# A change to a kernel

A Trainium2 kernel in raw Bass. Each change is traced through the code before it is run; then its result is given, and at the end why.

## The inputs

From the reference program:

~~~python
kernel_name = 'mk_dlrm_tower_d1_rec_r8_0fd68d'
~~~

The reference program's inputs, by name, type and shape:

~~~text
dense_ctx: float32 [512, 16]
ids: int32 [512, 32]
tbl_0: float32 [1000, 64]
tbl_1: float32 [1000, 64]
tbl_2: float32 [1000, 64]
tbl_3: float32 [12500, 64]
tbl_4: float32 [125000, 64]
tbl_5: float32 [12500, 64]
tbl_6: float32 [12500, 64]
tbl_7: float32 [1250, 64]
tbl_8: float32 [12500, 64]
tbl_9: float32 [12500, 64]
tbl_10: float32 [12500, 64]
tbl_11: float32 [12500, 64]
tbl_12: float32 [12500, 64]
tbl_13: float32 [12500, 64]
tbl_14: float32 [125000, 64]
tbl_15: float32 [1000, 64]
tbl_16: float32 [1000, 64]
tbl_17: float32 [12500, 64]
tbl_18: float32 [1250, 64]
tbl_19: float32 [12500, 64]
tbl_20: float32 [1250, 64]
tbl_21: float32 [12500, 64]
tbl_22: float32 [12500, 64]
tbl_23: float32 [1250, 64]
tbl_24: float32 [12500, 64]
tbl_25: float32 [1000, 64]
tbl_26: float32 [1000, 64]
tbl_27: float32 [1000, 64]
tbl_28: float32 [1000, 64]
tbl_29: float32 [1000, 64]
tbl_30: float32 [12500, 64]
tbl_31: float32 [12500, 64]
W_top1: float32 [512, 512]
b_top1: float32 [512]
W_top2: float32 [512, 256]
b_top2: float32 [256]
W_top3: float32 [256, 1]
L0_rec_kernel: float32 [64, 496, 64]
~~~

## The kernel

This version passes the check below. Lines that stand in the diff are not repeated here, as marked.

~~~python
import concourse.bass as bass
# ... lines 2 to 12 stand in the diff
RELU = mybir.ActivationFunctionType.Relu
P = 128
FEATURES, EMB, BATCH = 32, 64, 512
BTILES = BATCH // P
COUPLES = FEATURES // 2
# ... lines 18 to 94 stand in the diff
            return ctx.enter_context(nc.sbuf_tensor(name, shape, dt))
        def sem(name):
            return ctx.enter_context(nc.semaphore(name))
# ... lines 98 to 112 stand in the diff
        z_t = late[:, 0, :, :]
        dense_sb = late[:, 1, :, :]
        w1_sb = late[:, 2, :, :]
        b1_sb = sb("b1_sb", [P, H1T])
        w2_sb = sb("w2_sb", [P, H1T, H2])
        b2_sb = sb("b2_sb", [P, H2T])
# ... lines 119 to 134 stand in the diff
        weights_in = sem("weights_in")
        zeroed = sem("zeroed")
# ... lines 137 to 162 stand in the diff
        z_copied = sem("z_copied")
        h1_sum = sem("h1_sum")
        h1_ready = sem("h1_ready")
        h2_sum = sem("h2_sum")
        h2_ready = sem("h2_ready")
        y_sum = sem("y_sum")
        y_ready = sem("y_ready")
        y_out = sem("y_out")
        block = ctx.enter_context(nc.Block())
        @block.gpsimd
        def _(pool):
# ... lines 174 to 323 stand in the diff
                nc.scalar.activation(h1_t[:, n, :], bil[:, n // 2, n % 2, :], RELU,
                                     bias=b1_sb[:, n:n + 1]).then_inc(h1_ready, 1)
            for n in range(H2T):
                act.wait_ge(h2_sum, n + 1)
                nc.scalar.activation(h2_t[:, n, :], bil[:, 2, n, :], RELU,
                                     bias=b2_sb[:, n:n + 1]).then_inc(h2_ready, 1)
            act.wait_ge(y_sum, 1)
            nc.scalar.activation(y_sb[:, :], t_ps[:, 0:P], COPY).then_inc(y_ready, 1)
        @block.vector
        def _(dve):
            nc.vector.memset(ident[:, :], 0.0).then_inc(zeroed, 1)
            nc.vector.memset(pick[:, :], 0.0).then_inc(pick_zeroed, 1)
# ... lines 336 to 540 stand in the diff
                                 z_t[:, BLOCKS - 1, :], start=False, stop=True).then_inc(h1_sum, 1)
            for n in range(H1T):
                pe.wait_ge(h1_ready, n + 1)
                for m in range(H2T):
                    last = nc.tensor.matmul(bil[:, 2, m, :], w2_sb[:, n, m * P:(m + 1) * P], h1_t[:, n, :],
                                            start=(n == 0), stop=(n == H1T - 1))
                    if n == H1T - 1:
                        last.then_inc(h2_sum, 1)
            for m in range(H2T):
                pe.wait_ge(h2_ready, m + 1)
                for c in range(BTILES):
                    last = nc.tensor.matmul(
                        t_ps[c * STRIP:(c + 1) * STRIP, 0:P], w3_sb[:, m, :], h2_t[:, m, c * P:(c + 1) * P],
                        start=(m == 0), stop=(m == H2T - 1), tile_position=(0, c * STRIP))
            last.then_inc(y_sum, 1)
def kernel(**inputs):
    import numpy as np
    import concourse.bacc as bacc
# ... lines 559 to 595 stand in the diff
        "w1": w1_rows.transpose(1, 0, 2),
        "b1": np.asarray(inputs["b_top1"]).reshape(H1T, P).T,
        "w2": np.asarray(inputs["W_top2"]).reshape(H1T, P, H2).transpose(1, 0, 2),
        "b2": np.asarray(inputs["b_top2"]).reshape(H2T, P).T,
        "w3": w3,
    }
    nc = bacc.Bacc("TRN2", target_bir_lowering=False, num_devices=1)
    aps = {}
    for name in list(arrays):
        array = np.ascontiguousarray(arrays.pop(name))
        arrays[name + "_dram"] = array
        aps[name] = nc.dram_tensor(name + "_dram", array.shape, mybir.dt.from_np(array.dtype),
                                   kind="ExternalInput").ap()
    out = nc.dram_tensor("out_dram", (BATCH, 1), F32, kind="ExternalOutput").ap()
    build(nc, aps["ids"], aps["ids_hot"], [aps[f"tbl_{n}"] for n in ORDER], aps["kpairs"], aps["dense_rows"],
          aps["w1"], aps["b1"], aps["w2"], aps["b2"], aps["w3"], out.rearrange("(c b) o -> c (b o)", b=P))
    result = run_bass_kernel_spmd(nc, [arrays], core_ids=[0])
    return result.results[0]["out_dram"]
~~~

## The check

Each version is built for the chip and then run in the instruction-level simulator with its race detector on. The run must end, and the outputs must be finite and agree with the reference within bounds. A version can fail by a data race, a semaphore race, a deadlock, NaN or inf, wrong values, a read of memory that it has not written, or a refusal by the build. The simulator fills memory that was never written with NaN and refuses most reads of bytes that still belong to an earlier tile.

## Change 1, to the kernel above

~~~diff
--- before.py
+++ after.py
@@ -2,11 +2,9 @@
 from concourse import mybir
 from contextlib import ExitStack
 F32 = mybir.dt.float32
-F32R = mybir.dt.float32r
 I32 = mybir.dt.int32
 MULT = mybir.AluOpType.mult
 ADD = mybir.AluOpType.add
-SUB = mybir.AluOpType.subtract
 IS_EQUAL = mybir.AluOpType.is_equal
 NOT_EQUAL = mybir.AluOpType.not_equal
 COPY = mybir.ActivationFunctionType.Copy
@@ -18,77 +16,54 @@
 TABLE_ROWS = (1000, 1000, 1000, 12500, 125000, 12500, 12500, 1250, 12500, 12500, 12500, 12500, 12500, 12500,
               125000, 1000, 1000, 12500, 1250, 12500, 1250, 12500, 12500, 1250, 12500, 1000, 1000, 1000, 1000,
               1000, 12500, 12500)
-HOT_COUPLES = (0, 2)
-DUPLICATED = 4
-GATHERED = tuple(k for k in range(COUPLES) if k not in HOT_COUPLES)
-EARLY_FEATURES = [j for j in range(DUPLICATED) if j // 2 in GATHERED]
-ITEMS = [("feature", j) for j in EARLY_FEATURES] + [("couple", k) for k in GATHERED if 2 * k >= DUPLICATED]
-HOT = 2 * len(HOT_COUPLES)
+HOT = (0, 1, 3)
+GATHERED = tuple(c for c in range(COUPLES) if c not in HOT)
 HOT_ROWS = 1000
 HOT_CHUNKS = 8
 HOT_PARTS = HOT_ROWS // HOT_CHUNKS
-HOT_FEATURES = [n for n in range(FEATURES) if TABLE_ROWS[n] == HOT_ROWS][:HOT]
+HOT_SPRAYED = HOT_PARTS // 16 * 16
+HOT_FEATURES = [n for n in range(FEATURES) if TABLE_ROWS[n] == HOT_ROWS][:2 * len(HOT)]
 COLD_FEATURES = [n for n in range(FEATURES) if n not in HOT_FEATURES]
-ORDER = [HOT_FEATURES[2 * HOT_COUPLES.index(k) + h] if k in HOT_COUPLES else
-         COLD_FEATURES[2 * GATHERED.index(k) + h] for k in range(COUPLES) for h in range(2)]
-TILES = [(j, m) for j in range(1, FEATURES) for m in range((j + 1) // 2)]
-NTILES = len(TILES)
-ROUND = 4
-ROUNDS = NTILES // ROUND
-STEPS = NTILES // 2
-CHUNK = 16
-CHUNKS = NTILES // CHUNK
-CHUNK_ROUNDS = CHUNK // ROUND
-BLOCK_ROUNDS = P // (2 * ROUND)
-BLOCKS = ROUNDS // BLOCK_ROUNDS
+ORDER = [HOT_FEATURES[2 * HOT.index(c) + h] if c in HOT else COLD_FEATURES[2 * GATHERED.index(c) + h]
+         for c in range(COUPLES) for h in range(2)]
+STEPS = []
+for _c in range(COUPLES):
+    STEPS += [(_c, _m) for _m in range(_c)]
+    if _c % 2:
+        STEPS.append((_c, None))
+NSTEPS = len(STEPS)
+FIRST_STEP = [min((g for g, (c, m) in enumerate(STEPS) if c == k), default=0) for k in range(COUPLES)]
+CHUNK = 8
+CHUNKS = NSTEPS // CHUNK
+GROUP = 4
+GROUPS = NSTEPS // GROUP
+BLOCK_ROUNDS = 16
+BLOCKS = 4
+BLOCK_GROUPS = GROUPS // BLOCKS
 STRIP = 32
 PAIRS = FEATURES * (FEATURES - 1) // 2
 DENSE = 16
 H1, H2 = 512, 256
 H1T, H2T = H1 // P, H2 // P
-X_SLOTS = 4
-TABLE_SLOTS = 4
-M_SLOTS = 6
-HOT_SLOTS = 16
-K_SLOTS = 3
-PROD_SLOTS = 4
+X_SLOTS = 5
+PROD_SLOTS = 8
 BIL_SLOTS = 3
-FIRST_STEPS = 3
-AHEAD = 6
-POOL_FROM = 10
-WEIGHTS_AT = 5
-def first_tile(j):
-    return j // 2 * ((j + 1) // 2)
-def item_step(n):
-    kind, i = ITEMS[n]
-    j = i if kind == "feature" else 2 * i
-    last = i if kind == "feature" else 2 * i + 1
-    slot_free = -(-first_tile(max(0, last - M_SLOTS + 1)) // 2)
-    ahead = max(0, first_tile(j) - AHEAD) // 2
-    return max(slot_free, ahead, item_step(n - 1) + 1 if n else 0)
-def items_of(k):
-    return [n for n, (kind, i) in enumerate(ITEMS) if (i // 2 if kind == "feature" else i) == k]
-def copies_before(n):
-    return sum(kind == "couple" for kind, _ in ITEMS[:n])
-def position(f):
-    return 2 * HOT_COUPLES[f // 2] + f % 2
-def chunk_round(q):
-    return max(0, CHUNK_ROUNDS * q - 5)
-def high_round(q):
-    return max(q > 1, chunk_round(q) - 3)
-def z_row(tile, second):
-    r = tile // ROUND
-    return r // BLOCK_ROUNDS, STRIP * (tile % ROUND) + 2 * (r % BLOCK_ROUNDS) + second
+HOT_SLOTS = 8
+HOT_AT = CHUNKS - HOT_SLOTS
+WEIGHTS_AT = 10
+def arrival_step(c):
+    if c < 3:
+        return 0
+    if c == 3:
+        return 3
+    return FIRST_STEP[c] - (1 if c < 10 else 3)
+def z_row(g, t, h):
+    r = g // 2
+    return r // BLOCK_ROUNDS, STRIP * (2 * (g % 2) + t) + 2 * (r % BLOCK_ROUNDS) + h
 def build(nc, ids, ids_hot, tables, kpairs, dense_rows, w1, b1, w2, b2, w3, out):
-    items_at, chunks_at, high_at = {}, {}, {}
-    for n in range(len(ITEMS)):
-        items_at.setdefault(item_step(n), []).append(n)
-    for q in range(CHUNKS):
-        chunks_at.setdefault(chunk_round(q), []).append(q)
-        high_at.setdefault(high_round(q), []).append(q)
-    uses = [("hot", k) for k in HOT_COUPLES] + [("tiles", g) for g in range(STEPS)]
-    bil_slot = {use: n % BIL_SLOTS for n, use in enumerate(uses)}
-    before = {use: uses[n - BIL_SLOTS] for n, use in enumerate(uses) if n >= BIL_SLOTS}
+    arrivals_at = {}
+    for c in range(COUPLES):
+        arrivals_at.setdefault(arrival_step(c), []).append(c)
     ctx = ExitStack()
     with ctx:
         def sb(name, shape, dt=F32):
@@ -98,15 +73,9 @@
         ids_sb = sb("ids_sb", [P, BTILES, FEATURES], I32)
         x_rows = sb("x_rows", [P, X_SLOTS, BTILES, 2 * EMB])
         hot_row = sb("hot_row", [P, HOT_CHUNKS])
-        hot_table = sb("hot_table", [P, TABLE_SLOTS, HOT_CHUNKS, 2, EMB], F32R)
-        one_hot = sb("one_hot", [P, HOT_SLOTS - 4, BATCH], F32R)
         ident = sb("ident", [P, P])
         x_t = sb("x_t", [P, COUPLES, BATCH])
-        x_split = sb("x_split", [P, 2, 2, BATCH], F32R)
-        moving = sb("moving", [P, M_SLOTS, 2, BATCH], F32R)
-        k_raw = sb("k_raw", [P, 2, CHUNK // 2 * P])
-        k_split = sb("k_split", [P, 2, 2, CHUNK // 2 * P], F32R)
-        k_st = sb("k_st", [P, K_SLOTS, CHUNK, P], F32R)
+        k_sb = sb("k_sb", [P, CHUNKS, CHUNK * P])
         prod = sb("prod", [P, PROD_SLOTS, 2, BATCH])
         pick = sb("pick", [P, 2 * STRIP - 2])
         late = sb("late", [P, 3, BLOCKS, BATCH])
@@ -119,16 +88,13 @@
         w3_sb = sb("w3_sb", [P, H2T, STRIP])
         y_sb = sb("y_sb", [P, P])
         early = late[:, :, :, :].rearrange("p a b n -> p (a b) n")
-        hot_ids = early[:, 0:HOT, :].bitcast(I32)
-        hot_raw = early[:, HOT:2 * HOT, :].rearrange("p f (c e) -> p f c e", e=EMB)
-        one_hots = [one_hot[0:HOT_PARTS, i, :] for i in range(HOT_SLOTS - 4)] + [
-            x_split[0:HOT_PARTS, i // 2, i % 2, :] for i in range(4)]
+        hot_ids = early[:, 0:2 * len(HOT), :].bitcast(I32)
+        hot_table = early[:, 2 * len(HOT):4 * len(HOT), :].rearrange("p f (c e) -> p f c e", e=EMB)
+        one_hot = k_sb[:, HOT_AT:CHUNKS, :].rearrange("p s (f b) -> p s f b", f=2)
         h2_t = prod[:, 0, :, :]
         h1_t = prod[:, 1:3, :, :].rearrange("p a b n -> p (a b) n")
         bil = ctx.enter_context(nc.psum_tensor("bil", [P, BIL_SLOTS, 2, BATCH], F32))
         z_ps = ctx.enter_context(nc.psum_tensor("z_ps", [P, BATCH], F32))
-        def hot_bank(f):
-            return z_ps[:, :] if f == HOT - 1 else bil[:, bil_slot["hot", HOT_COUPLES[f // 2]], f % 2, :]
         t_ps = ctx.enter_context(nc.psum_tensor("t_ps", [P, BATCH], F32))
         ids_in = sem("ids_in")
         dense_in = [sem(f"dense_in{g}") for g in range(BLOCKS)]
@@ -137,26 +103,15 @@
         pick_zeroed = sem("pick_zeroed")
         ident_ready = sem("ident_ready")
         pick_ready = sem("pick_ready")
-        gathered = [[sem(f"gathered{i}_{h}") for h in range(2)] for i in range(X_SLOTS)]
+        gathered = [sem(f"gathered{i}") for i in range(X_SLOTS)]
         rows_numbered = sem("rows_numbered")
-        hot_ids_in = [sem(f"hot_ids_in{f}") for f in range(HOT)]
-        hot_raw_in = [sem(f"hot_raw_in{f}") for f in range(HOT)]
-        hot_high = sem("hot_high")
-        hot_low = sem("hot_low")
+        hot_ids_in = [sem(f"hot_ids_in{n}") for n in range(len(HOT))]
+        hot_table_in = [sem(f"hot_table_in{n}") for n in range(len(HOT))]
         hot_made = sem("hot_made")
         hot_used = sem("hot_used")
-        hot_added = sem("hot_added")
-        hot_ready = sem("hot_ready")
-        transposed = sem("transposed")
-        x_high = sem("x_high")
-        x_low = sem("x_low")
+        x_made = sem("x_made")
         x_ready = sem("x_ready")
-        x_copied = sem("x_copied")
-        k_in = [sem(f"k_in{i}") for i in range(2)]
-        k_high = sem("k_high")
-        k_low = sem("k_low")
-        k_low_late = sem("k_low_late")
-        k_placed = [sem(f"k_placed{i}") for i in range(K_SLOTS)]
+        k_in = [sem(f"k_in{q}") for q in range(CHUNKS)]
         bil_done = sem("bil_done")
         prod_done = sem("prod_done")
         summed = sem("summed")
@@ -174,150 +129,61 @@
             pool.wait_ge(zeroed, 1)
             nc.gpsimd.affine_select(out=ident[:, :], in_=ident[:, :], compare_op=NOT_EQUAL, fill=1.0,
                                     base=0, pattern=[[-1, P]], channel_multiplier=1).then_inc(ident_ready, 1)
-            nc.gpsimd.iota(hot_row[0:HOT_PARTS, :], pattern=[[1, HOT_CHUNKS]], base=0,
+            nc.gpsimd.iota(hot_row[:, :], pattern=[[1, HOT_CHUNKS]], base=0,
                            channel_multiplier=HOT_CHUNKS,
                            allow_small_or_imprecise_dtypes=True).then_inc(rows_numbered, 1)
             pool.wait_ge(ids_in, 16)
             for n, k in enumerate(GATHERED):
                 if n >= X_SLOTS:
-                    pool.wait_ge(transposed, items_of(GATHERED[n - X_SLOTS])[-1] + 1)
+                    pool.wait_ge(x_made, n - X_SLOTS + 1)
                 for half in range(2):
                     for c in range(BTILES):
                         nc.gpsimd.indirect_dma_start(
                             x_rows[:, n % X_SLOTS, c, half * EMB:(half + 1) * EMB], None, tables[2 * k + half],
                             bass.IndirectOffsetOnAxis(ap=ids_sb[:, c, 2 * k + half:2 * k + half + 1], axis=0),
-                        ).then_inc(gathered[n % X_SLOTS][half], 16)
-            for q in range(POOL_FROM, CHUNKS):
-                pool.wait_ge(k_high, q + 1)
-                nc.gpsimd.tensor_tensor(k_split[:, q % 2, 1, :], k_raw[:, q % 2, :],
-                                        k_split[:, q % 2, 0, :].bitcast(F32), SUB).then_inc(k_low_late, 1)
+                        ).then_inc(gathered[n % X_SLOTS], 16)
         @block.sync
         def _(sp):
             sp.dma_start(ids_sb[:, :, :], ids).then_inc(ids_in, 16)
-            def load_hot(f):
-                sp.dma_start(hot_ids[0:HOT_PARTS, f, :],
-                             ids_hot[f:f + 1, :].broadcast_to([HOT_PARTS, BATCH])).then_inc(hot_ids_in[f], 16)
-                sp.dma_start(hot_raw[0:HOT_PARTS, f, :, :],
-                             tables[position(f)].rearrange("(p c) e -> p c e", c=HOT_CHUNKS)).then_inc(hot_raw_in[f], 16)
-            for f in range(HOT):
-                load_hot(f)
-                if f == 1:
-                    sp.dma_start(k_raw[:, 0, :], kpairs[0, :, :]).then_inc(k_in[0], 16)
-            sp.dma_start(k_raw[:, 1, :], kpairs[1, :, :]).then_inc(k_in[1], 16)
-            half = CHUNK // 2
-            for q in range(CHUNKS):
-                if q == WEIGHTS_AT:
-                    sp.wait_ge(hot_low, HOT)
-                    sp.wait_ge(hot_made, HOT_CHUNKS * HOT)
-                if WEIGHTS_AT <= q < WEIGHTS_AT + BLOCKS:
-                    g = q - WEIGHTS_AT
+            def load_hot(n):
+                sp.dma_start(hot_ids[:, 2 * n:2 * n + 2, :],
+                             ids_hot[n:n + 1, :, :].broadcast_to([P, 2, BATCH])).then_inc(hot_ids_in[n], 16)
+                for h in range(2):
+                    rows = tables[2 * HOT[n] + h].rearrange("(p c) e -> p c e", c=HOT_CHUNKS)
+                    for first, last in ((0, HOT_SPRAYED), (HOT_SPRAYED, HOT_PARTS)):
+                        sp.dma_start(hot_table[first:last, 2 * n + h, :, :],
+                                     rows[first:last, :, :]).then_inc(hot_table_in[n], 16)
+            def load_k(q):
+                sp.dma_start(k_sb[:, q, :], kpairs[q, :, :]).then_inc(k_in[q], 16)
+            load_hot(0)
+            load_hot(1)
+            load_k(0)
+            load_hot(2)
+            for q in range(1, HOT_AT):
+                load_k(q)
+            sp.wait_ge(hot_used, HOT_CHUNKS * len(HOT))
+            for q in range(HOT_AT, CHUNKS):
+                load_k(q)
+                if q < HOT_AT + BLOCKS:
+                    g = q - HOT_AT
                     sp.dma_start(dense_sb[:, g, :], dense_rows[:, g, :]).then_inc(dense_in[g], 16)
-                elif WEIGHTS_AT + BLOCKS <= q < WEIGHTS_AT + 2 * BLOCKS:
-                    g = q - WEIGHTS_AT - BLOCKS
+                else:
+                    g = q - HOT_AT - BLOCKS
                     sp.dma_start(w1_sb[:, g, :], w1[:, g, :]).then_inc(weights_in, 16)
                     sp.dma_start(w2_sb[:, g, :], w2[:, g, :]).then_inc(weights_in, 16)
-                elif q == WEIGHTS_AT + 2 * BLOCKS:
-                    for dst, src in ((b1_sb[:, :], b1), (b2_sb[:, :], b2), (w3_sb[:, :, :], w3)):
-                        sp.dma_start(dst, src).then_inc(weights_in, 16)
-                sp.wait_ge(k_high, q + 1)
-                if q < POOL_FROM:
-                    sp.wait_ge(k_low, q + 1)
-                else:
-                    sp.wait_ge(k_low_late, q - POOL_FROM + 1)
-                if q + 2 < CHUNKS:
-                    sp.dma_start(k_raw[:, q % 2, :], kpairs[q + 2, :, :]).then_inc(k_in[q % 2], 16)
-                if q >= K_SLOTS:
-                    sp.wait_ge(bil_done, (q - K_SLOTS + 1) * CHUNK // 2)
-                for tiles in range(2):
-                    for part in range(2):
-                        sp.dma_start(
-                            k_st[part * EMB:(part + 1) * EMB, q % K_SLOTS,
-                                 tiles * half:(tiles + 1) * half, :].bitcast(F32),
-                            k_split[tiles * EMB:(tiles + 1) * EMB, q % 2, part, :].bitcast(F32).rearrange(
-                                "p (t n) -> p t n", t=half),
-                        ).then_inc(k_placed[q % K_SLOTS], 16)
+            for dst, src in ((b1_sb[:, :], b1), (b2_sb[:, :], b2), (w3_sb[:, :, :], w3)):
+                sp.dma_start(dst, src).then_inc(weights_in, 16)
             sp.wait_ge(y_ready, 1)
             sp.dma_start(out, y_sb[0:P:STRIP, :]).then_inc(y_out, 16)
             sp.wait_ge(y_out, 16)
         @block.scalar
         def _(act):
-            def split_k(q):
-                act.wait_ge(k_in[q % 2], 16 * (q // 2 + 1))
-                if q >= 2:
-                    act.wait_ge(k_placed[(q - 2) % K_SLOTS], 64 * ((q - 2) // K_SLOTS + 1))
-                nc.scalar.activation(k_split[:, q % 2, 0, :], k_raw[:, q % 2, :], COPY).then_inc(k_high, 1)
-            def split_table(f):
-                act.wait_ge(hot_raw_in[f], 16)
-                if f >= TABLE_SLOTS:
-                    act.wait_ge(hot_used, HOT_CHUNKS * (f - TABLE_SLOTS + 1))
-                nc.scalar.activation(hot_table[0:HOT_PARTS, f % TABLE_SLOTS, :, 0, :], hot_raw[0:HOT_PARTS, f, :, :],
-                                     COPY).then_inc(hot_high, 1)
-            def wait_for_slot(j):
-                last = j - M_SLOTS
-                if last >= 0 and first_tile(last + 1) > 0:
-                    act.wait_ge(bil_done, (first_tile(last + 1) - 1) // 2 + 1)
-                if last >= 0 and last // 2 in HOT_COUPLES:
-                    act.wait_ge(hot_added, 2 * HOT_COUPLES.index(last // 2) + last % 2 + 1)
-            def prepare_hot(f):
-                j = position(f)
-                act.wait_ge(hot_used, HOT_CHUNKS * (f + 1))
-                wait_for_slot(j)
-                for part in range(2):
-                    for copy in range(2):
-                        last = nc.scalar.activation(
-                            moving[copy * EMB:(copy + 1) * EMB, j % M_SLOTS, part, :],
-                            hot_bank(f)[part * EMB:(part + 1) * EMB, :], COPY)
-                last.then_inc(hot_ready, 1)
-            def prepare_feature(n):
-                j = ITEMS[n][1]
-                rows = slice(j % 2 * EMB, (j % 2 + 1) * EMB)
-                act.wait_ge(transposed, n + 1)
-                wait_for_slot(j)
-                nc.scalar.activation(moving[:, j % M_SLOTS, 0, :], t_ps[:, :], COPY).then_inc(x_high, 1)
-                act.wait_ge(x_low, n + 1)
-                nc.scalar.activation(x_t[rows, j // 2, :], t_ps[rows, :], COPY).then_inc(x_ready, 1)
-            def prepare_couple(n):
-                k = ITEMS[n][1]
-                act.wait_ge(transposed, n + 1)
-                s = n % 2
-                if n >= 2 and ITEMS[n - 2][0] == "couple":
-                    act.wait_ge(x_copied, 2 * copies_before(n - 2) + 2)
-                nc.scalar.activation(x_split[:, s, 0, :], t_ps[:, :], COPY).then_inc(x_high, 1)
-                for feature in range(2):
-                    wait_for_slot(2 * k + feature)
-                    rows = slice(feature * EMB, (feature + 1) * EMB)
-                    for part in range(2):
-                        if part == 0:
-                            act.wait_ge(x_high, n + 1)
-                        else:
-                            act.wait_ge(x_low, n + 1)
-                        for copy in range(2):
-                            last = nc.scalar.activation(
-                                moving[copy * EMB:(copy + 1) * EMB, (2 * k + feature) % M_SLOTS, part, :],
-                                x_split[rows, s, part, :].bitcast(F32), COPY)
-                    last.then_inc(x_copied, 1)
-                    if feature == 0:
-                        nc.scalar.activation(x_t[:, k, :], t_ps[:, :], COPY).then_inc(x_ready, 1)
-            split_table(0)
-            split_table(1)
-            split_k(0)
-            split_table(2)
-            split_table(3)
-            prepare_hot(0)
-            split_k(1)
-            prepare_hot(1)
-            prepare_feature(0)
-            prepare_feature(1)
-            prepare_hot(2)
-            prepare_hot(3)
-            prepare_couple(2)
-            split_k(2)
-            for g in range(FIRST_STEPS, STEPS):
-                if g % 2 == 0:
-                    for q in high_at.get(g // 2, []):
-                        split_k(q)
-                for n in items_at.get(g, []):
-                    prepare_couple(n)
+            for c in range(COUPLES):
+                if c in HOT:
+                    act.wait_ge(hot_used, HOT_CHUNKS * (HOT.index(c) + 1))
+                else:
+                    act.wait_ge(x_made, GATHERED.index(c) + 1)
+                nc.scalar.activation(x_t[:, c, :], t_ps[:, :], COPY).then_inc(x_ready, 1)
             act.wait_ge(weights_in, 16 * (2 * BLOCKS + 3))
             for n in range(H1T):
                 act.wait_ge(h1_sum, n + 1)
@@ -336,205 +202,116 @@
             dve.wait_ge(pick_zeroed, 1)
             nc.vector.memset(pick[0:EMB, STRIP - 2:STRIP - 1], 1.0)
             nc.vector.memset(pick[EMB:P, STRIP - 1:STRIP], 1.0).then_inc(pick_ready, 1)
-            def split_k(q):
-                dve.wait_ge(k_high, q + 1)
-                nc.vector.tensor_tensor(k_split[:, q % 2, 1, :], k_raw[:, q % 2, :],
-                                        k_split[:, q % 2, 0, :].bitcast(F32), SUB).then_inc(k_low, 1)
-            def split_table(f):
-                dve.wait_ge(hot_high, f + 1)
-                nc.vector.tensor_tensor(hot_table[0:HOT_PARTS, f % TABLE_SLOTS, :, 1, :],
-                                        hot_raw[0:HOT_PARTS, f, :, :],
-                                        hot_table[0:HOT_PARTS, f % TABLE_SLOTS, :, 0, :].bitcast(F32),
-                                        SUB).then_inc(hot_low, 1)
-            def match(f, first, last):
-                dve.wait_ge(hot_ids_in[f], 16)
-                for c in range(first, last):
-                    made = f * HOT_CHUNKS + c
+            def match(n):
+                dve.wait_ge(hot_ids_in[n], 16)
+                for c in range(HOT_CHUNKS):
+                    made = n * HOT_CHUNKS + c
                     if made >= HOT_SLOTS:
                         dve.wait_ge(hot_used, made - HOT_SLOTS + 1)
-                    nc.vector.tensor_scalar(one_hots[made % HOT_SLOTS], hot_ids[0:HOT_PARTS, f, :],
+                    nc.vector.tensor_scalar(one_hot[0:HOT_PARTS, made % HOT_SLOTS, :, :],
+                                            hot_ids[0:HOT_PARTS, 2 * n:2 * n + 2, :],
                                             hot_row[0:HOT_PARTS, c:c + 1], None, IS_EQUAL).then_inc(hot_made, 1)
-            def add_hot(f):
-                j = position(f)
-                rows = slice(j % 2 * EMB, (j % 2 + 1) * EMB)
-                dve.wait_ge(hot_ready, f + 1)
-                nc.vector.tensor_tensor(x_t[rows, j // 2, :], moving[EMB:P, j % M_SLOTS, 0, :].bitcast(F32),
-                                        moving[EMB:P, j % M_SLOTS, 1, :].bitcast(F32), ADD).then_inc(hot_added, 1)
-            def split_x(n):
-                kind, i = ITEMS[n]
-                dve.wait_ge(x_high, n + 1)
-                parts = moving[:, i % M_SLOTS, :, :] if kind == "feature" else x_split[:, n % 2, :, :]
-                nc.vector.tensor_tensor(parts[:, 1, :], t_ps[:, :], parts[:, 0, :].bitcast(F32),
-                                        SUB).then_inc(x_low, 1)
-            starts = {first_tile(2 * m + 2) - 1 for m in range(COUPLES)}
             def multiply(g):
+                c, m = STEPS[g]
                 dve.wait_ge(bil_done, g + 1)
                 if g >= PROD_SLOTS:
-                    dve.wait_ge(summed, (g - PROD_SLOTS) // 2 + 1)
-                for tile in (2 * g, 2 * g + 1):
-                    m = TILES[tile][1]
-                    if tile in starts:
-                        if m in GATHERED:
-                            dve.wait_ge(x_ready, items_of(m)[-1] + 1)
-                        else:
-                            dve.wait_ge(hot_added, 2 * HOT_COUPLES.index(m) + 2)
-                slot = bil_slot["tiles", g]
-                ma, mb = TILES[2 * g][1], TILES[2 * g + 1][1]
-                if mb == ma + 1:
-                    nc.vector.tensor_tensor(prod[:, g % PROD_SLOTS, :, :], bil[:, slot, :, :],
-                                            x_t[:, ma:ma + 2, :], MULT).then_inc(prod_done, 1)
-                else:
-                    nc.vector.tensor_tensor(prod[:, g % PROD_SLOTS, 0, :], bil[:, slot, 0, :],
-                                            x_t[:, ma, :], MULT)
-                    nc.vector.tensor_tensor(prod[:, g % PROD_SLOTS, 1, :], bil[:, slot, 1, :],
-                                            x_t[:, mb, :], MULT).then_inc(prod_done, 1)
+                    dve.wait_ge(summed, (g - PROD_SLOTS) // GROUP + 1)
+                if m is None:
+                    x = x_t[:, c - 1:c + 1, :]
+                else:
+                    x = x_t[:, m:m + 1, :].broadcast_to([P, 2, BATCH])
+                nc.vector.tensor_tensor(prod[:, g % PROD_SLOTS, :, :], bil[:, g % BIL_SLOTS, :, :],
+                                        x, MULT).then_inc(prod_done, 1)
             def finish_block(g):
-                dve.wait_ge(summed, BLOCK_ROUNDS * (g + 1))
+                dve.wait_ge(summed, BLOCK_GROUPS * (g + 1))
                 dve.wait_ge(dense_in[g], 16)
                 nc.vector.tensor_tensor(z_t[:, g, :], z_ps[:, :], dense_sb[:, g, :], ADD).then_inc(z_copied, 1)
             dve.wait_ge(rows_numbered, 1)
-            match(0, 0, 2)
-            split_table(0)
-            match(0, 2, HOT_CHUNKS)
-            split_k(0)
-            split_table(1)
-            match(1, 0, HOT_CHUNKS)
-            add_hot(0)
-            split_table(2)
-            match(2, 0, HOT_CHUNKS // 2)
-            add_hot(1)
-            split_x(0)
-            match(2, HOT_CHUNKS // 2, HOT_CHUNKS)
-            split_x(1)
-            split_table(3)
-            match(3, 0, HOT_CHUNKS // 2)
-            match(3, HOT_CHUNKS // 2, HOT_CHUNKS)
-            multiply(0)
-            split_k(1)
-            multiply(1)
-            add_hot(2)
-            add_hot(3)
-            split_x(2)
-            multiply(2)
-            for g in range(FIRST_STEPS, STEPS):
-                if g % 2 == 0:
-                    for q in chunks_at.get(g // 2, []):
-                        if 1 < q < POOL_FROM:
-                            split_k(q)
-                if g % (2 * BLOCK_ROUNDS) == 2:
-                    finish_block(g // (2 * BLOCK_ROUNDS) - 1)
+            for n in range(len(HOT)):
+                match(n)
+            for g in range(NSTEPS):
+                if g % (GROUP * BLOCK_GROUPS) == 2 * GROUP and g > 2 * GROUP:
+                    finish_block(g // (GROUP * BLOCK_GROUPS) - 1)
                 multiply(g)
-                for n in items_at.get(g, []):
-                    split_x(n)
             finish_block(BLOCKS - 1)
         @block.tensor
         def _(pe):
-            def wait_for_banks(*use):
-                kind, n = before.get(use, (None, None))
-                if kind == "tiles":
-                    pe.wait_ge(prod_done, n + 1)
-                if kind == "hot":
-                    pe.wait_ge(hot_ready, min(HOT - 1, 2 * HOT_COUPLES.index(n) + 2))
-            def look_up(f, first=0, last=HOT_CHUNKS):
-                if first == 0:
-                    pe.wait_ge(hot_low, f + 1)
-                    if f % 2 == 0:
-                        wait_for_banks("hot", HOT_COUPLES[f // 2])
-                for c in range(first, last):
-                    made = f * HOT_CHUNKS + c
+            def look_up(c):
+                n = HOT.index(c)
+                pe.wait_ge(hot_table_in[n], 64)
+                if c >= 1:
+                    pe.wait_ge(x_ready, c)
+                for q in range(HOT_CHUNKS):
+                    made = n * HOT_CHUNKS + q
                     pe.wait_ge(hot_made, made + 1)
-                    nc.tensor.matmul(
-                        hot_bank(f),
-                        hot_table[0:HOT_PARTS, f % TABLE_SLOTS, c, :, :].rearrange("p a e -> p (a e)"),
-                        one_hots[made % HOT_SLOTS], start=(c == 0), stop=(c == HOT_CHUNKS - 1),
-                    ).then_inc(hot_used, 1)
-            def transpose(n):
-                kind, i = ITEMS[n]
-                k = i // 2 if kind == "feature" else i
-                slot = GATHERED.index(k) % X_SLOTS
-                for half in [i % 2] if kind == "feature" else [0, 1]:
-                    pe.wait_ge(gathered[slot][half], 16 * BTILES * (GATHERED.index(k) // X_SLOTS + 1))
-                if n >= 1:
-                    pe.wait_ge(x_ready, n)
-                for c in range(BTILES):
-                    if kind == "feature":
-                        for copy in range(2):
-                            last = nc.tensor.matmul(
-                                t_ps[copy * EMB:(copy + 1) * EMB, c * P:(c + 1) * P],
-                                x_rows[:, slot, c, i % 2 * EMB:(i % 2 + 1) * EMB], ident[:, :],
-                                tile_position=(0, copy * EMB))
-                    else:
-                        last = nc.tensor.transpose(t_ps[:, c * P:(c + 1) * P], x_rows[:, slot, c, :], ident[:, :])
-                last.then_inc(transposed, 1)
+                    for h in range(2):
+                        last = nc.tensor.matmul(
+                            t_ps[h * EMB:(h + 1) * EMB, :], hot_table[0:HOT_PARTS, 2 * n + h, q, :],
+                            one_hot[0:HOT_PARTS, made % HOT_SLOTS, h, :],
+                            start=(q == 0), stop=(q == HOT_CHUNKS - 1), tile_position=(0, h * EMB))
+                    last.then_inc(hot_used, 1)
+            def transpose(c):
+                n = GATHERED.index(c)
+                pe.wait_ge(gathered[n % X_SLOTS], 16 * 2 * BTILES * (n // X_SLOTS + 1))
+                if c >= 1:
+                    pe.wait_ge(x_ready, c)
+                for b in range(BTILES):
+                    last = nc.tensor.transpose(t_ps[:, b * P:(b + 1) * P], x_rows[:, n % X_SLOTS, b, :], ident[:, :])
+                last.then_inc(x_made, 1)
+            def arrive(c):
+                if c in HOT:
+                    look_up(c)
+                else:
+                    transpose(c)
             def contract(g):
-                slot = bil_slot["tiles", g]
-                wait_for_banks("tiles", g)
+                c, m = STEPS[g]
+                if g % CHUNK == 0:
+                    pe.wait_ge(k_in[g // CHUNK], 16)
+                if g == FIRST_STEP[c]:
+                    pe.wait_ge(x_ready, c + 1)
+                if g >= BIL_SLOTS:
+                    pe.wait_ge(prod_done, g - BIL_SLOTS + 1)
                 for t in range(2):
-                    tile = 2 * g + t
-                    j = TILES[tile][0]
-                    for part in range(2):
+                    rows = slice(t * EMB, (t + 1) * EMB)
+                    moving = c - 1 if m is None and t == 0 else c
+                    last = nc.tensor.matmul(
+                        bil[:, g % BIL_SLOTS, t, :], k_sb[rows, g // CHUNK, g % CHUNK * P:(g % CHUNK + 1) * P],
+                        x_t[rows, moving, :], start=True, stop=True, tile_position=(t * EMB, 0))
+                last.then_inc(bil_done, 1)
+            def sum_group(b):
+                pe.wait_ge(prod_done, GROUP * (b + 1))
+                if b % BLOCK_GROUPS == 0 and b > 0:
+                    pe.wait_ge(z_copied, b // BLOCK_GROUPS)
+                for g in range(GROUP * b, GROUP * (b + 1)):
+                    s = g // 2 % BLOCK_ROUNDS
+                    for t in range(2):
+                        strip = 2 * (g % 2) + t
                         last = nc.tensor.matmul(
-                            bil[:, slot, t, :], k_st[:, tile // CHUNK % K_SLOTS, tile % CHUNK, :],
-                            moving[:, j % M_SLOTS, part, :], start=(part == 0), stop=(part == 1))
-                last.then_inc(bil_done, 1)
-            def step(g):
-                if g % (CHUNK // 2) == 0:
-                    q = g // (CHUNK // 2)
-                    pe.wait_ge(k_placed[q % K_SLOTS], 64 * (q // K_SLOTS + 1))
-                for j in sorted({TILES[2 * g][0], TILES[2 * g + 1][0]}):
-                    if first_tile(j) >= 2 * g:
-                        if j // 2 in HOT_COUPLES:
-                            pe.wait_ge(hot_ready, 2 * HOT_COUPLES.index(j // 2) + j % 2 + 1)
-                        elif j < DUPLICATED:
-                            pe.wait_ge(x_low, ITEMS.index(("feature", j)) + 1)
-                        else:
-                            pe.wait_ge(x_copied, 2 * copies_before(ITEMS.index(("couple", j // 2))) + j % 2 + 1)
-                contract(g)
-            def sum_round(r):
-                g, s = r // BLOCK_ROUNDS, r % BLOCK_ROUNDS
-                pe.wait_ge(prod_done, 2 * r + 2)
-                if r == 0:
-                    pe.wait_ge(hot_ready, HOT)
-                if s == 0 and g >= 1:
-                    pe.wait_ge(z_copied, g)
-                for c in range(ROUND):
-                    last = nc.tensor.matmul(
-                        z_ps[c * STRIP:(c + 1) * STRIP, :],
-                        pick[:, STRIP - 2 - 2 * s:2 * STRIP - 2 - 2 * s],
-                        prod[:, (2 * r + c // 2) % PROD_SLOTS, c % 2, :],
-                        start=(s == 0), stop=(s == BLOCK_ROUNDS - 1), tile_position=(0, c * STRIP))
+                            z_ps[strip * STRIP:(strip + 1) * STRIP, :],
+                            pick[:, STRIP - 2 - 2 * s:2 * STRIP - 2 - 2 * s],
+                            prod[:, g % PROD_SLOTS, t, :],
+                            start=(s == 0), stop=(s == BLOCK_ROUNDS - 1), tile_position=(0, strip * STRIP))
                 last.then_inc(summed, 1)
             pe.wait_ge(ident_ready, 1)
             pe.wait_ge(pick_ready, 1)
-            look_up(0)
-            look_up(1)
-            transpose(0)
-            look_up(2, 0, HOT_CHUNKS // 2)
-            transpose(1)
-            look_up(2, HOT_CHUNKS // 2, HOT_CHUNKS)
-            step(0)
-            step(1)
-            look_up(3)
-            step(2)
-            transpose(2)
-            for g in range(FIRST_STEPS, STEPS):
-                for n in items_at.get(g, []):
-                    transpose(n)
-                step(g)
-                if g % 2 == 1:
-                    sum_round(g // 2 - 1)
+            for g in range(NSTEPS):
+                for c in arrivals_at.get(g, []):
+                    arrive(c)
+                contract(g)
+                if g % GROUP == GROUP - 1 and g >= GROUP:
+                    sum_group(g // GROUP - 1)
             def sum_ready_blocks(n):
                 for g in range(BLOCKS - 1):
                     nc.tensor.matmul(bil[:, n // 2, n % 2, :], w1_sb[:, g, n * P:(n + 1) * P], z_t[:, g, :],
                                      start=(g == 0), stop=False)
             pe.wait_ge(weights_in, 16 * (2 * BLOCKS + 3))
             pe.wait_ge(z_copied, BLOCKS - 1)
-            pe.wait_ge(prod_done, STEPS - 2)
+            pe.wait_ge(prod_done, NSTEPS - 1)
+            sum_ready_blocks(0)
+            sum_ready_blocks(1)
+            sum_group(GROUPS - 1)
             sum_ready_blocks(2)
             sum_ready_blocks(3)
-            sum_round(ROUNDS - 1)
-            sum_ready_blocks(0)
-            sum_ready_blocks(1)
             pe.wait_ge(z_copied, BLOCKS)
             for n in range(H1T):
                 nc.tensor.matmul(bil[:, n // 2, n % 2, :], w1_sb[:, BLOCKS - 1, n * P:(n + 1) * P],
@@ -559,37 +336,46 @@
     from concourse.bass_utils import run_bass_kernel_spmd
     first, second = np.triu_indices(FEATURES, k=1)
     number = {(int(i), int(j)): n for n, (i, j) in enumerate(zip(first, second))}
-    def pair(tile, h):
-        j, m = TILES[tile]
-        if 2 * m + h == j:
-            return PAIRS, False
-        a, b = ORDER[2 * m + h], ORDER[j]
-        return number[min(a, b), max(a, b)], b < a
+    def pair(g, t, h):
+        c, m = STEPS[g]
+        if m is not None:
+            return ORDER[2 * c + t], ORDER[2 * m + h]
+        if h == t:
+            return None
+        return ORDER[2 * (c - 1 + t) + t], ORDER[2 * (c - 1 + t) + h]
     weight = np.asarray(inputs["L0_rec_kernel"])
     both = np.concatenate([weight.transpose(1, 0, 2), weight.transpose(1, 2, 0),
                            np.zeros((1, EMB, EMB), weight.dtype)])
-    pairs = [pair(t, h) for t in range(NTILES) for h in range(2)]
-    padded = both[[2 * PAIRS if n == PAIRS else n + PAIRS * turned for n, turned in pairs]].transpose(1, 0, 2)
-    kpairs = padded.reshape(EMB, CHUNKS, 2, CHUNK // 2 * P).transpose(1, 2, 0, 3).reshape(
-        CHUNKS, P, CHUNK // 2 * P)
+    chosen = np.full((NSTEPS, 2, 2), 2 * PAIRS)
+    row_of = np.full((BLOCKS, P), PAIRS)
+    dense_of = np.full((BLOCKS, P), DENSE)
+    empty = 0
+    for g in range(NSTEPS):
+        for t in range(2):
+            for h in range(2):
+                at = z_row(g, t, h)
+                features = pair(g, t, h)
+                if features is None:
+                    row_of[at], dense_of[at] = PAIRS + empty, empty
+                    empty += 1
+                else:
+                    b, a = features
+                    n = number[min(a, b), max(a, b)]
+                    chosen[g, t, h] = n + PAIRS * (b < a)
+                    row_of[at] = n
+    kpairs = both[chosen].transpose(0, 1, 3, 2, 4).reshape(CHUNKS, CHUNK, P, P).transpose(0, 2, 1, 3).reshape(
+        CHUNKS, P, CHUNK * P)
     w1 = np.asarray(inputs["W_top1"])
-    row_of = np.full((BLOCKS, P), PAIRS)
-    for t in range(NTILES):
-        for h in range(2):
-            row_of[z_row(t, h)] = pair(t, h)[0]
-    dense_of = np.full((BLOCKS, P), DENSE)
-    paddings = [z_row(t, 1) for t, (j, m) in enumerate(TILES) if 2 * m + 1 == j]
-    for d, at in enumerate(paddings):
-        row_of[at], dense_of[at] = PAIRS + d, d
     w1_rows = w1[row_of]
     dense = np.asarray(inputs["dense_ctx"]).T
     dense_rows = np.concatenate([dense, np.zeros((1, BATCH), dense.dtype)], axis=0)[dense_of]
     w3 = np.zeros((P, H2T, STRIP), w1.dtype)
     w3[:, :, 0] = np.asarray(inputs["W_top3"]).reshape(H2T, P).T
     ids = np.asarray(inputs["ids"])[:, ORDER]
+    hot_columns = [2 * c + h for c in HOT for h in range(2)]
     arrays = {
         "ids": ids.reshape(BTILES, P, FEATURES).transpose(1, 0, 2),
-        "ids_hot": ids[:, [position(f) for f in range(HOT)]].T,
+        "ids_hot": ids[:, hot_columns].T.reshape(len(HOT), 2, BATCH),
         **{f"tbl_{n}": np.asarray(inputs[f"tbl_{n}"]) for n in range(FEATURES)},
         "kpairs": kpairs,
         "dense_rows": dense_rows.transpose(1, 0, 2),
~~~

### Trace

**Step 1. The hunks in order.**
- Constants: F32R and SUB go. HOT=(0,1,3), X_SLOTS 5, PROD_SLOTS 8, CHUNK 8, GROUP 4, STEPS built per couple, and `arrival_step`.
- Buffers: `k_sb` [P,16,1024] replaces the split and placed K buffers. `one_hot` aliases `k_sb[:, 8:16]`. `hot_ids` and `hot_table` alias `late`.
- Semaphores: one `gathered` per slot, `k_in` per chunk, `hot_table_in`, `x_made`.
- Pool: `affine_select`, `iota`, then gathers only. SP: hot loads, K chunks, then dense and weights after `hot_used`. ACT: one copy per couple. DVE: match, multiply, finish_block. PE: look_up, transpose, contract, sum_group, reordered tail.
- Host: pair selection, `kpairs`, `row_of`, `ids_hot` as (3,2,512).

**Step 2. Constants.** The sum of c for 0..15 is 120, plus 8 for odd c, so NSTEPS=128, CHUNKS=16, GROUPS=32, BLOCK_GROUPS=8, HOT_AT=8. FIRST_STEP is 0,0,2,4,8,12,18,24,32,40,50,60,72,84,98,112. Arrivals fall at 0,0,0,3,7,11,17,23,31,39,47,57,69,81,95,109, in couple order.

**Step 3. Space.** Bytes per partition: x_rows 10240, x_t 32768, k_sb 65536, prod 32768, late 24576, w2 4096 and about 2100 for the small ones, about 172000 in all. That is far below the roughly 208 KiB usable. PSUM holds 6+1+1 = 8 banks, exactly the eight there are.

**Step 4. Does any name outlive its removal?** `SUB`, `F32R`, `position`, `STEPS` as a count and `ROUNDS` do not recur in the printed new text; the host uses `hot_columns`. ORDER takes six 1000-row tables, and at least six exist (0,1,2,15,16,25).

**Step 5. Hot load and match.** Each n has 2 halves × 2 row ranges (0:112, 112:125) = 4 DMAs, 64 counts, and PE waits 64, the full count. `hot_ids_in[n]` gets 16. `hot_row` holds 8p+c, matching `"(p c) e -> p c e"`. One-hot slot made%8 waits `hot_used >= made-7`. The last, made=23, needs 16.

**Step 6. Can match block everything?** PE at g=0 does look_up(0), look_up(1), transpose(2), giving hot_used=16. DVE can then finish all 24 matches. PE goes on with contract 0,1,2, which have no prod_done wait, then look_up(3) before contract(3), needing hot_made 24 and x_ready 3. ACT supplies 3 from hot_used 8, 16 and x_made 1. No cycle forms.

**Step 7. t_ps.** `pe.wait_ge(x_ready, c)` precedes each rewrite, and ACT's copy waits on hot_used 8/16/24 or on x_made. In look_up the halves write partitions 0-63 and 64-127 of one bank, each with start at q==0. The PSUM page of the Trainium skill clears bits per bank × quadrants written, so the second half's start leaves the first half's sum intact.

**Step 8. Aliases: can late DMAs overwrite live hot data?** Dense lands on early rows 4-7, w1 on rows 8-11, K chunks 8-15 on `one_hot`. SP passes `sp.wait_ge(hot_used, 24)` first. Each lookup waited on hot_made, so DVE's reads of hot_ids and writes of one_hot are covered as well. z_t covers rows 0-3, written from DVE g=40 on, behind `summed`, which follows the lookups on PE. Closed.

**Step 9. Gathers.** For n=5 the Pool waits x_made 1, and transpose 0 had waited 128 on slot 0. PE next waits 256, and the last (n=12) waits 384 on slot 2. Each slot has its own semaphore and only one use is in flight.

**Step 10. contract.** K=64, M=128, N=512. Stationary and moving start at the same partition, 0 or 64, agreeing with `tile_position=(t * EMB, 0)`. Do two row tiles meet in a bank? They write `bil[:, slot, 0]` and `bil[:, slot, 1]`, each a full 2 KiB bank, so no. x_ready ≥ c+1 is taken at the first step of c: 2 at g=0, 4 at g=4, 16 at g=112. k_in is waited on at every g%8==0. bil reuse waits prod_done g-2.

**Step 11. multiply without its own x_ready wait.** The removed waits ordered DVE reads of x_t after their writer. Now `dve.wait_ge(bil_done, g + 1)` does so through PE: g=0 reads couple 0 and PE had x_ready ≥ 2; g=1 reads couples 0 and 1; g=127 reads 14 and 15 after x_ready ≥ 16. There is one PSUM input, and the other input is x_t in SBUF with a repeated read dimension, [P,2,512]. That access is ordered.

**Step 12. prod and sums.** multiply(8) waits summed 1, and sum_group(0) runs after contract(7), needing prod_done 4. multiply(39) waits 8; sum_group(7) ran at PE step 35. DVE at g=40 runs finish_block(0), needing summed 8. PE at step 39 runs contract(39) first and then sum_group(8), waiting z_copied 1, which DVE gives before multiply(40). multiply(40) then needs 9, available. The same pattern holds at 72 and 104. The condition `g > 2 * GROUP` skips g=8.

**Step 13. z rows.** For step g, s=g//2%16 and strip=2(g%2)+t. The pick slice puts its ones at columns 2s and 2s+1, the same row as `z_row`. 128·2·2 = 512 rows are each hit once. Each strip starts at s=0 in its own quadrant, with g even for strips 0,1 and odd for 2,3.

**Step 14. Pair maths.** Contraction is over b=ORDER[2c+t], output over a=ORDER[2m+h], turned when b<a, the same orientation as before. For m None, t=0 uses couple c-1 and t=1 couple c on both PE and DVE; the h==t entries are zero blocks, 16 in all, which carry the dense rows. 480+16 = 496 real pairs. The `kpairs` axes become chunk, (t,i), step, (h,j), matching `k_sb`.

**Step 15. Tail.** prod_done ≥ 127 frees slot 0 (last use 126) for h1 tiles 0,1. Tiles 2,3 use slot 1 (last use 127), after sum_group(31) waited 128. Slot 2 was last used at 125. Weights count 8+3 = 11 DMAs, 176, as awaited. ACT writes h1_t over prod only after h1_sum, behind z_copied 4. t_ps reuse for y follows x_ready 16.

**Step 16. Weighing.** No fault was found. The riskiest access is the K DMA over `one_hot`, closed by `sp.wait_ge(hot_used, HOT_CHUNKS * len(HOT))`. What remains is whether the builder accepts fp32 row-tiled matmuls and the SBUF `broadcast_to`; no printed rule forbids either. The forecast is a pass.

Verdict before the run: it passes the check (chance of passing: 88 in 100).

### Result

The version passed the check. It also gave the right result on a Trainium2 chip.

## Why change 1 passed

A near version failed with a data race:

~~~text
PsumBankConflict: PSUM bank conflict (core 0): PE WRITE(bil) and the earlier DVE READ(bil) both use PSUM bank 2, partitions 0-31, and nothing orders them: the earlier instruction is DVE instruction #159 and engine PE is only synchronized with DVE instructions through #158.
Prior Instruction I-915 : DVE TensorTensor wait:S[summed]>=30 out=[dt.float32@prod_set+7168:[[8192, 128], [1, 1024]]] in=[dt.float32@bil_set+1024:[[3072, 128], [1, 1024]], dt.float32@x_t_set+7168:[[8192, 128], [1, 1024]]] op=AluOpType.mult  update:S[prod_done]++1
[cut]
~~~

From that version to this one:

~~~diff
--- before.py
+++ after.py
@@ -308,9 +308,9 @@
             pe.wait_ge(z_copied, BLOCKS - 1)
             pe.wait_ge(prod_done, NSTEPS - 1)
+            sum_ready_blocks(0)
+            sum_ready_blocks(1)
+            sum_group(GROUPS - 1)
             sum_ready_blocks(2)
             sum_ready_blocks(3)
-            sum_group(GROUPS - 1)
-            sum_ready_blocks(0)
-            sum_ready_blocks(1)
             pe.wait_ge(z_copied, BLOCKS)
             for n in range(H1T):
~~~

The place most easily broken is the tail, where `sum_ready_blocks(n)` writes `bil[:, n // 2, n % 2, :]` over contraction slots that DVE may still be reading. With `g % BIL_SLOTS` and 128 steps, step 126 last uses slot 0 and step 127 slot 1. `pe.wait_ge(prod_done, NSTEPS - 1)` waits 127, which clears slot 0 but not slot 1. So tiles 0 and 1 may go first. Tiles 2 and 3 follow `sum_group(GROUPS - 1)`, whose `pe.wait_ge(prod_done, GROUP * (b + 1))` waits 128.

The near version kept the old order, tiles 2 and 3 first. Its message fits exactly. The DVE read at `bil_set+1024` is slot 1, `prod_set+7168` is slot 7 = 127 % 8, `x_t_set+7168` starts at couple 14, and `summed` 30 is (127 - 8) // 4 + 1. DVE #159 is therefore `multiply(127)`, and PE was synchronized only through #158, `multiply(126)`.

The old order was sound in the kernel before, because two hot uses preceded the steps in `uses`. Step 125 last used slot 1, cleared by `pe.wait_ge(prod_done, STEPS - 2)`, and step 127 used slot 0, cleared by the 128 in `sum_round(ROUNDS - 1)`.

The deciding rule comes from the message and the Trainium skill's PSUM page: two engines' accesses to one bank and quadrant must be ordered.

The trace in hindsight. The forecast was right. Step 15 decided it: it matched slot 0 to last use 126 and wait 127, and slot 1 to last use 127 and wait 128, the very pairing the near version breaks. Step 16 called the K DMA over `one_hot` the riskiest access; the near run broke in the tail instead, which step 15 had already closed. Its two open doubts, row-tiled fp32 matmuls and the `broadcast_to` operand, are settled by the build and by the chip run.

To carry over. When a change alters how steps map to rotating PSUM slots, recompute the last user of each slot and check that every tail write into it follows a wait covering that user, even where the tail's order is inherited.
